# Whole kernel: embedding gather, three CIN layers and the top MLP as one hand-synchronised five-engine pipeline with per-engine loops over groups

A Trainium2 kernel in raw Bass, reviewed for correctness before it was run.

## The reference

~~~python
import numpy as np
import jax
import jax.numpy as jnp
def _softmax(x, axis=-1):
    return jax.nn.softmax(x, axis=axis)
def _gelu(x):
    return jax.nn.gelu(x, approximate=True)
def _silu(x):
    return jax.nn.silu(x)
def _sigmoid(x):
    return jax.nn.sigmoid(x)
def _layernorm(x, axis=-1, eps=1e-05):
    m = jnp.mean(x, axis=axis, keepdims=True)
    v = jnp.var(x, axis=axis, keepdims=True)
    return (x - m) / jnp.sqrt(v + eps)
def _scatter_add(tgt, idx, src, axis=0):
    return tgt.at[idx].add(src)
def _segment_sum(src, seg, n):
    return jax.ops.segment_sum(src, seg, n)
kernel_name = 'mk_dlrm_tower_d1_rec_r8_92a173'
def setup_inputs(seed: int=0):
    np.random.seed(seed)
    _w = jnp.asarray
    def _rec_inputs():
        import jax
        import jax.numpy as jnp
        _tk = jax.random.key(seed)
        dense_ctx = jax.random.normal(jax.random.fold_in(_tk, 190), (1024, 16), jnp.float32)
        ids = jnp.stack([jax.random.randint(jax.random.fold_in(_tk, 200 + f), (1024,), 0, v, jnp.int32) for f, v in enumerate([125000, 125000, 125000, 1000, 125000, 1250, 12500, 12500, 1000, 125000, 1250, 1000, 1000, 1250, 1250, 1250, 125000, 12500, 12500, 125000, 1250, 12500, 1250, 1250, 1250, 1250, 125000, 12500, 125000, 1250, 12500, 125000, 1250, 1000, 125000, 125000, 1250, 1000, 125000])], axis=1)
        tbl_0 = 0.05 * jax.random.normal(jax.random.fold_in(_tk, 500 + 0), (125000, 16), jnp.float32)
        tbl_1 = 0.05 * jax.random.normal(jax.random.fold_in(_tk, 500 + 1), (125000, 16), jnp.float32)
        tbl_2 = 0.05 * jax.random.normal(jax.random.fold_in(_tk, 500 + 2), (125000, 16), jnp.float32)
        tbl_3 = 0.05 * jax.random.normal(jax.random.fold_in(_tk, 500 + 3), (1000, 16), jnp.float32)
        tbl_4 = 0.05 * jax.random.normal(jax.random.fold_in(_tk, 500 + 4), (125000, 16), jnp.float32)
        tbl_5 = 0.05 * jax.random.normal(jax.random.fold_in(_tk, 500 + 5), (1250, 16), jnp.float32)
        tbl_6 = 0.05 * jax.random.normal(jax.random.fold_in(_tk, 500 + 6), (12500, 16), jnp.float32)
        tbl_7 = 0.05 * jax.random.normal(jax.random.fold_in(_tk, 500 + 7), (12500, 16), jnp.float32)
        tbl_8 = 0.05 * jax.random.normal(jax.random.fold_in(_tk, 500 + 8), (1000, 16), jnp.float32)
        tbl_9 = 0.05 * jax.random.normal(jax.random.fold_in(_tk, 500 + 9), (125000, 16), jnp.float32)
        tbl_10 = 0.05 * jax.random.normal(jax.random.fold_in(_tk, 500 + 10), (1250, 16), jnp.float32)
        tbl_11 = 0.05 * jax.random.normal(jax.random.fold_in(_tk, 500 + 11), (1000, 16), jnp.float32)
        tbl_12 = 0.05 * jax.random.normal(jax.random.fold_in(_tk, 500 + 12), (1000, 16), jnp.float32)
        tbl_13 = 0.05 * jax.random.normal(jax.random.fold_in(_tk, 500 + 13), (1250, 16), jnp.float32)
        tbl_14 = 0.05 * jax.random.normal(jax.random.fold_in(_tk, 500 + 14), (1250, 16), jnp.float32)
        tbl_15 = 0.05 * jax.random.normal(jax.random.fold_in(_tk, 500 + 15), (1250, 16), jnp.float32)
        tbl_16 = 0.05 * jax.random.normal(jax.random.fold_in(_tk, 500 + 16), (125000, 16), jnp.float32)
        tbl_17 = 0.05 * jax.random.normal(jax.random.fold_in(_tk, 500 + 17), (12500, 16), jnp.float32)
        tbl_18 = 0.05 * jax.random.normal(jax.random.fold_in(_tk, 500 + 18), (12500, 16), jnp.float32)
        tbl_19 = 0.05 * jax.random.normal(jax.random.fold_in(_tk, 500 + 19), (125000, 16), jnp.float32)
        tbl_20 = 0.05 * jax.random.normal(jax.random.fold_in(_tk, 500 + 20), (1250, 16), jnp.float32)
        tbl_21 = 0.05 * jax.random.normal(jax.random.fold_in(_tk, 500 + 21), (12500, 16), jnp.float32)
        tbl_22 = 0.05 * jax.random.normal(jax.random.fold_in(_tk, 500 + 22), (1250, 16), jnp.float32)
        tbl_23 = 0.05 * jax.random.normal(jax.random.fold_in(_tk, 500 + 23), (1250, 16), jnp.float32)
        tbl_24 = 0.05 * jax.random.normal(jax.random.fold_in(_tk, 500 + 24), (1250, 16), jnp.float32)
        tbl_25 = 0.05 * jax.random.normal(jax.random.fold_in(_tk, 500 + 25), (1250, 16), jnp.float32)
        tbl_26 = 0.05 * jax.random.normal(jax.random.fold_in(_tk, 500 + 26), (125000, 16), jnp.float32)
        tbl_27 = 0.05 * jax.random.normal(jax.random.fold_in(_tk, 500 + 27), (12500, 16), jnp.float32)
        tbl_28 = 0.05 * jax.random.normal(jax.random.fold_in(_tk, 500 + 28), (125000, 16), jnp.float32)
        tbl_29 = 0.05 * jax.random.normal(jax.random.fold_in(_tk, 500 + 29), (1250, 16), jnp.float32)
        tbl_30 = 0.05 * jax.random.normal(jax.random.fold_in(_tk, 500 + 30), (12500, 16), jnp.float32)
        tbl_31 = 0.05 * jax.random.normal(jax.random.fold_in(_tk, 500 + 31), (125000, 16), jnp.float32)
        tbl_32 = 0.05 * jax.random.normal(jax.random.fold_in(_tk, 500 + 32), (1250, 16), jnp.float32)
        tbl_33 = 0.05 * jax.random.normal(jax.random.fold_in(_tk, 500 + 33), (1000, 16), jnp.float32)
        tbl_34 = 0.05 * jax.random.normal(jax.random.fold_in(_tk, 500 + 34), (125000, 16), jnp.float32)
        tbl_35 = 0.05 * jax.random.normal(jax.random.fold_in(_tk, 500 + 35), (125000, 16), jnp.float32)
        tbl_36 = 0.05 * jax.random.normal(jax.random.fold_in(_tk, 500 + 36), (1250, 16), jnp.float32)
        tbl_37 = 0.05 * jax.random.normal(jax.random.fold_in(_tk, 500 + 37), (1000, 16), jnp.float32)
        tbl_38 = 0.05 * jax.random.normal(jax.random.fold_in(_tk, 500 + 38), (125000, 16), jnp.float32)
        _rk = jax.random.fold_in(_tk, 7)
        W_top1 = 0.05 * jax.random.normal(jax.random.fold_in(_tk, 801), (400, 512), jnp.float32)
        W_top2 = 0.0441942 * jax.random.normal(jax.random.fold_in(_tk, 802), (512, 256), jnp.float32)
        W_top3 = 0.0625 * jax.random.normal(jax.random.fold_in(_tk, 803), (256, 1), jnp.float32)
        b_top1 = jnp.zeros((512,), jnp.float32)
        b_top2 = jnp.zeros((256,), jnp.float32)
        return (dense_ctx, ids, tbl_0, tbl_1, tbl_2, tbl_3, tbl_4, tbl_5, tbl_6, tbl_7, tbl_8, tbl_9, tbl_10, tbl_11, tbl_12, tbl_13, tbl_14, tbl_15, tbl_16, tbl_17, tbl_18, tbl_19, tbl_20, tbl_21, tbl_22, tbl_23, tbl_24, tbl_25, tbl_26, tbl_27, tbl_28, tbl_29, tbl_30, tbl_31, tbl_32, tbl_33, tbl_34, tbl_35, tbl_36, tbl_37, tbl_38, W_top1, b_top1, W_top2, b_top2, W_top3)
    dense_ctx, ids, tbl_0, tbl_1, tbl_2, tbl_3, tbl_4, tbl_5, tbl_6, tbl_7, tbl_8, tbl_9, tbl_10, tbl_11, tbl_12, tbl_13, tbl_14, tbl_15, tbl_16, tbl_17, tbl_18, tbl_19, tbl_20, tbl_21, tbl_22, tbl_23, tbl_24, tbl_25, tbl_26, tbl_27, tbl_28, tbl_29, tbl_30, tbl_31, tbl_32, tbl_33, tbl_34, tbl_35, tbl_36, tbl_37, tbl_38, W_top1, b_top1, W_top2, b_top2, W_top3 = _rec_inputs()
    def _L0_rec_setup():
        import jax, jax.numpy as jnp
        import numpy as np
        B, F0, D = (512, 39, 16)
        CIN = [128, 128, 128]
        def _cin_layer(X0, Xi, W, b):
            H = W.shape[0]
            F0_, Fi = (X0.shape[1], Xi.shape[1])
            Wr = W.reshape(H, F0_, Fi)
            return jnp.einsum('hjk,bjd,bkd->bhd', Wr, X0, Xi) + b[None, :, None]
        key = jax.random.key(seed)
        ks = jax.random.split(key, 4)
        x = jax.random.normal(ks[0], (B, F0, D), dtype=jnp.float32)
        fields = [F0] + CIN
        inp = {'embedded_features': x}
        for i in range(len(CIN)):
            cin = F0 * fields[i]
            cout = fields[i + 1]
            kw = jax.random.fold_in(ks[1], i)
            inp[f'W{i}'] = jax.random.normal(kw, (cout, cin), dtype=jnp.float32) / np.sqrt(cin)
            inp[f'b{i}'] = jnp.zeros((cout,), dtype=jnp.float32)
        return inp
    _L0_rec_all = _L0_rec_setup()
    _L0_rec_in = {k: v for k, v in _L0_rec_all.items() if k in ('W0', 'b0', 'W1', 'b1', 'W2', 'b2')}
    del _L0_rec_all
    return {'dense_ctx': dense_ctx, 'ids': ids, 'tbl_0': tbl_0, 'tbl_1': tbl_1, 'tbl_2': tbl_2, 'tbl_3': tbl_3, 'tbl_4': tbl_4, 'tbl_5': tbl_5, 'tbl_6': tbl_6, 'tbl_7': tbl_7, 'tbl_8': tbl_8, 'tbl_9': tbl_9, 'tbl_10': tbl_10, 'tbl_11': tbl_11, 'tbl_12': tbl_12, 'tbl_13': tbl_13, 'tbl_14': tbl_14, 'tbl_15': tbl_15, 'tbl_16': tbl_16, 'tbl_17': tbl_17, 'tbl_18': tbl_18, 'tbl_19': tbl_19, 'tbl_20': tbl_20, 'tbl_21': tbl_21, 'tbl_22': tbl_22, 'tbl_23': tbl_23, 'tbl_24': tbl_24, 'tbl_25': tbl_25, 'tbl_26': tbl_26, 'tbl_27': tbl_27, 'tbl_28': tbl_28, 'tbl_29': tbl_29, 'tbl_30': tbl_30, 'tbl_31': tbl_31, 'tbl_32': tbl_32, 'tbl_33': tbl_33, 'tbl_34': tbl_34, 'tbl_35': tbl_35, 'tbl_36': tbl_36, 'tbl_37': tbl_37, 'tbl_38': tbl_38, 'W_top1': W_top1, 'b_top1': b_top1, 'W_top2': W_top2, 'b_top2': b_top2, 'W_top3': W_top3, 'L0_rec_W0': _L0_rec_in['W0'], 'L0_rec_b0': _L0_rec_in['b0'], 'L0_rec_W1': _L0_rec_in['W1'], 'L0_rec_b1': _L0_rec_in['b1'], 'L0_rec_W2': _L0_rec_in['W2'], 'L0_rec_b2': _L0_rec_in['b2']}
def reference(dense_ctx, ids, tbl_0, tbl_1, tbl_2, tbl_3, tbl_4, tbl_5, tbl_6, tbl_7, tbl_8, tbl_9, tbl_10, tbl_11, tbl_12, tbl_13, tbl_14, tbl_15, tbl_16, tbl_17, tbl_18, tbl_19, tbl_20, tbl_21, tbl_22, tbl_23, tbl_24, tbl_25, tbl_26, tbl_27, tbl_28, tbl_29, tbl_30, tbl_31, tbl_32, tbl_33, tbl_34, tbl_35, tbl_36, tbl_37, tbl_38, W_top1, b_top1, W_top2, b_top2, W_top3, L0_rec_W0, L0_rec_b0, L0_rec_W1, L0_rec_b1, L0_rec_W2, L0_rec_b2):
    import jax
    import jax.numpy as jnp
    def _L0_rec_ref(embedded_features, W0, b0, W1, b1, W2, b2):
        import jax, jax.numpy as jnp
        import numpy as np
        B, F0, D = (512, 39, 16)
        CIN = [128, 128, 128]
        def _cin_layer(X0, Xi, W, b):
            H = W.shape[0]
            F0_, Fi = (X0.shape[1], Xi.shape[1])
            Wr = W.reshape(H, F0_, Fi)
            return jnp.einsum('hjk,bjd,bkd->bhd', Wr, X0, Xi) + b[None, :, None]
        X0 = embedded_features
        Ws = [(W0, b0), (W1, b1), (W2, b2)]
        Xi = X0
        res = []
        for W, b in Ws:
            Xi = _cin_layer(X0, Xi, W, b)
            res.append(Xi.sum(axis=2))
        return jnp.concatenate(res, axis=1)
    e = jnp.stack([tbl_0[ids[:, 0]], tbl_1[ids[:, 1]], tbl_2[ids[:, 2]], tbl_3[ids[:, 3]], tbl_4[ids[:, 4]], tbl_5[ids[:, 5]], tbl_6[ids[:, 6]], tbl_7[ids[:, 7]], tbl_8[ids[:, 8]], tbl_9[ids[:, 9]], tbl_10[ids[:, 10]], tbl_11[ids[:, 11]], tbl_12[ids[:, 12]], tbl_13[ids[:, 13]], tbl_14[ids[:, 14]], tbl_15[ids[:, 15]], tbl_16[ids[:, 16]], tbl_17[ids[:, 17]], tbl_18[ids[:, 18]], tbl_19[ids[:, 19]], tbl_20[ids[:, 20]], tbl_21[ids[:, 21]], tbl_22[ids[:, 22]], tbl_23[ids[:, 23]], tbl_24[ids[:, 24]], tbl_25[ids[:, 25]], tbl_26[ids[:, 26]], tbl_27[ids[:, 27]], tbl_28[ids[:, 28]], tbl_29[ids[:, 29]], tbl_30[ids[:, 30]], tbl_31[ids[:, 31]], tbl_32[ids[:, 32]], tbl_33[ids[:, 33]], tbl_34[ids[:, 34]], tbl_35[ids[:, 35]], tbl_36[ids[:, 36]], tbl_37[ids[:, 37]], tbl_38[ids[:, 38]]], axis=1)
    z = _L0_rec_ref(e, L0_rec_W0, L0_rec_b0, L0_rec_W1, L0_rec_b1, L0_rec_W2, L0_rec_b2)
    z = z.reshape(z.shape[0], -1)
    h = jnp.concatenate([z, dense_ctx], axis=1)
    h = jnp.maximum(h @ W_top1 + b_top1, 0.0)
    h = jnp.maximum(h @ W_top2 + b_top2, 0.0)
    y = h @ W_top3
    return y
_drawn_inputs = setup_inputs
def setup_inputs(seed=0):
    import zlib
    import numpy as np
    out = dict(_drawn_inputs(seed))
    spreads = {'b_top1': (0.0, 0.1),
     'b_top2': (0.0, 0.1),
     'L0_rec_b0': (0.0, 0.1),
     'L0_rec_b1': (0.0, 0.1),
     'L0_rec_b2': (0.0, 0.1)}
    factors = {'tbl_0': 8.0,
     'tbl_1': 5.721,
     'tbl_2': 5.342,
     'tbl_3': 6.964,
     'tbl_4': 8.0,
     'tbl_5': 8.0,
     'tbl_6': 8.0,
     'tbl_7': 6.749,
     'tbl_8': 8.0,
     'tbl_9': 8.0,
     'tbl_10': 8.0,
     'tbl_11': 6.948,
     'tbl_12': 8.0,
     'tbl_13': 8.0,
     'tbl_14': 4.183,
     'tbl_15': 5.748,
     'tbl_16': 8.0,
     'tbl_17': 8.0,
     'tbl_18': 8.0,
     'tbl_19': 5.824,
     'tbl_20': 6.889,
     'tbl_21': 8.0,
     'tbl_22': 8.0,
     'tbl_23': 8.0,
     'tbl_24': 8.0,
     'tbl_25': 7.068,
     'tbl_26': 6.196,
     'tbl_27': 8.0,
     'tbl_28': 8.0,
     'tbl_29': 8.0,
     'tbl_30': 6.558,
     'tbl_31': 6.503,
     'tbl_32': 8.0,
     'tbl_33': 6.402,
     'tbl_34': 8.0,
     'tbl_35': 7.539,
     'tbl_36': 8.0,
     'tbl_37': 6.585,
     'tbl_38': 8.0,
     'L0_rec_W0': 3.026}
    for name, (base, spread) in spreads.items():
        noise = np.random.default_rng([zlib.crc32(name.encode()), seed]).standard_normal(out[name].shape)
        drawn = base * np.exp(spread * noise) if base else spread * noise
        out[name] = jnp.asarray(drawn.astype(out[name].dtype))
    for name, factor in factors.items():
        out[name] = (out[name] * factor).astype(out[name].dtype)
    return out
~~~

## The kernel

A first version; none has passed the check yet.

The kernel gathers 39 embedding fields for 128 samples at a time and runs the CIN in blocks of 32 samples, with each engine on its own program and counting semaphores between them. Layer 0 uses the symmetry of field pairs, so that 20 cyclic shifts replace the 39 by 39 products. Layer 1 is a split float32r matmul whose field weighting is shared by Vector and Scalar and reduced on GpSimd. Layer 2 is needed only summed over the embedding axis, so it becomes pair sums followed by 39 accumulating matmuls, and the top MLP of one group is hidden under the blocks of the next.

~~~python
from contextlib import ExitStack
import numpy as np
import concourse.bass as bass
from concourse import mybir
F32 = mybir.dt.float32
F32R = mybir.dt.float32r
I32 = mybir.dt.int32
U32 = mybir.dt.uint32
ALU = mybir.AluOpType
ACT = mybir.ActivationFunctionType
AX = mybir.AxisListType
P = 128
NF = 39
D = 16
H = 128
B = 1024
GROUP = 128
GROUPS = B // GROUP
BLOCK = 32
BLOCKS = GROUP // BLOCK
COLS = BLOCK * D
TILE = P // D
TILES = BLOCK // TILE
PAIRS = TILES // 2
CHUNKS = 10
STEPS = PAIRS * CHUNKS
SHIFTS = NF // 2 + 1
ROWS0 = 3 * NF
CHUNKS0 = -(-SHIFTS // 3)
LO = 64
SELK = LO + NF
NP2 = NF + 1
FIELDS = [range(4 * c, min(4 * c + 4, NF)) for c in range(CHUNKS)]
ACT_CHUNKS = (3, 7)
TERMS = sum(len(FIELDS[c]) for c in ACT_CHUNKS)
DVE_UPTO, ACT_UPTO = [0], [0]
for c, f in enumerate(FIELDS):
    DVE_UPTO.append(DVE_UPTO[-1] + 2 * len(f) * (c not in ACT_CHUNKS))
    ACT_UPTO.append(ACT_UPTO[-1] + 2 * len(f) * (c in ACT_CHUNKS))
PER_PAIR = DVE_UPTO[-1]
GATHERS = 8
def rows0(c):
    return NF * min(3, SHIFTS - 3 * c)
def build(nc, t):
    ctx = ExitStack()
    with ctx:
        def sb(name, shape, dt=F32):
            return ctx.enter_context(nc.sbuf_tensor(name, shape, dt))
        def ps(name, shape):
            return ctx.enter_context(nc.psum_tensor(name, shape, F32))
        def sem(name):
            return ctx.enter_context(nc.semaphore(name))
        w1_hi = sb("w1_hi", [P, NF, H], F32R)
        w1_lo = sb("w1_lo", [P, NF, H], F32R)
        w2 = sb("w2", [P, NF, H])
        w0 = sb("w0", [ROWS0, CHUNKS0, H])
        w0_mirror = sb("w0_mirror", [ROWS0, CHUNKS0, H])
        pick_raw = sb("pick_raw", [SELK, CHUNKS0, ROWS0])
        pick = sb("pick", [SELK, CHUNKS0, ROWS0], F32R)
        ident = sb("ident", [P, P])
        own_row = sb("own_row", [P, TILE])
        bias0 = sb("bias0", [P, 1])
        bias1 = sb("bias1", [P, H])
        bias2 = sb("bias2", [P, 1])
        bias2_sum = sb("bias2_sum", [P, 1])
        wt1 = sb("wt1", [P, 3, 512])
        wt1_dense = sb("wt1_dense", [D, 512])
        wt2 = sb("wt2", [P, 4, 256])
        wt3 = sb("wt3", [P, 2])
        bt1 = sb("bt1", [P, 4])
        bt2 = sb("bt2", [P, 2])
        ids = sb("ids", [P, NF], I32)
        gathered = sb("gathered", [P, NF, D])
        e_rows = sb("e_rows", [P, D, ROWS0])
        x0 = sb("x0", [ROWS0, COLS])
        x0_split = sb("x0_split", [SELK, COLS], F32R)
        x0_t = [sb(f"x0_t{i}", [P, TILES, NF]) for i in range(2)]
        x0_blocks = [sb(f"x0_blocks{i}", [P, TILES, NP2, TILE]) for i in range(2)]
        prods = [sb(f"prods{i}", [ROWS0, COLS]) for i in range(2)]
        x1 = sb("x1", [P, COLS])
        x1_hi = [sb(f"x1_hi{i}", [P, COLS], F32R) for i in range(2)]
        x1_lo = [sb(f"x1_lo{i}", [P, COLS], F32R) for i in range(2)]
        terms = [[sb(f"terms{i}{q}", [P, TERMS + 1, H]) for q in range(2)] for i in range(2)]
        pair_sums = sb("pair_sums", [P, NP2, GROUP])
        w1_raw = pair_sums
        z0 = sb("z0", [P, GROUP])
        z_top = sb("z_top", [P, 3, GROUP])
        dense = sb("dense", [D, GROUP])
        h1 = sb("h1", [P, 4, GROUP])
        h2 = sb("h2", [P, 2, GROUP])
        y = sb("y", [1, GROUP])
        part = [[ps(f"part{i}{q}", [P, 512]) for q in range(2)] for i in range(2)]
        ps_pick = ps("ps_pick", [P, 512])
        ps_x1 = ps("ps_x1", [P, 512])
        ps_misc = ps("ps_misc", [P, 512])
        ps_top = ps("ps_top", [P, 512])
        s_w1 = sem("w1_loaded")
        s_w0 = sem("w0_loaded")
        s_const = sem("constants_loaded")
        s_top_w = sem("top_weights_loaded")
        s_ids = sem("ids_loaded")
        s_gathered = sem("tables_gathered")
        s_zeroed = sem("x0_split_zeroed")
        s_w1hi = sem("w1_hi_ready")
        s_w1lo = sem("w1_lo_ready")
        s_w0sum = sem("w0_folded")
        s_pick_r = sem("pick_ready")
        s_b2 = sem("bias2_sum_ready")
        s_ones = sem("own_row_columns_ready")
        s_erows = sem("e_rows_ready")
        s_turned = sem("x0_turned")
        s_x0 = sem("x0_ready")
        s_x0hi = sem("x0_hi_ready")
        s_x0lo = sem("x0_lo_ready")
        s_turned_t = sem("x0_t_turned")
        s_x0t = sem("x0_t_ready")
        s_blocks = sem("x0_blocks_ready")
        s_picked = sem("x0_picked")
        s_prods = sem("products_ready")
        s_l0 = sem("layer0_matmuls")
        s_x1 = sem("x1_ready")
        s_x1hi = sem("x1_hi_ready")
        s_x1lo = sem("x1_lo_ready")
        s_z0 = sem("z0_ready")
        s_part = sem("part_full")
        s_acc = sem("vector_terms_added")
        s_term = sem("scalar_terms_ready")
        s_tree = sem("gpsimd_sums")
        s_x2 = sem("x2_ready")
        s_p2 = sem("pair_sums_done")
        s_p2out = sem("pair_sums_stored")
        s_ztop = sem("z_top_copies")
        s_z2 = sem("z2_done")
        s_z2out = sem("z2_stored")
        s_dense = sem("dense_loaded")
        s_h1 = sem("h1_done")
        s_h1out = sem("h1_stored")
        s_h2 = sem("h2_done")
        s_h2out = sem("h2_stored")
        s_y = sem("y_done")
        s_yout = sem("y_copied")
        s_stored = sem("y_written")
        s_met = sem("transposes_begun")
        s_begun = sem("gathers_begun")
        def at(eng, s, count):
            if not isinstance(count, int) or count > 0:
                eng.wait_ge(s, count)
        def tile(q, n):
            return slice((2 * n + q) * P, (2 * n + q + 1) * P)
        block = ctx.enter_context(nc.Block())
        @block.sync
        def _(sp):
            sp.dma_start(ids[:], t["ids"][0:GROUP, :]).then_inc(s_ids, 16)
            sp.dma_start(ident[:], t["ident"]).then_inc(s_const, 16)
            sp.dma_start(own_row[:], t["own_row"]).then_inc(s_const, 16)
            sp.dma_start(pick_raw[:], t["pick"]).then_inc(s_const, 16)
            sp.dma_start(bias0[:], t["b0"]).then_inc(s_const, 16)
            sp.dma_start(bias1[:], t["b1"].to_broadcast([P, H])).then_inc(s_const, 16)
            sp.dma_start(bias2[:], t["b2"]).then_inc(s_const, 16)
            sp.dma_start(w1_raw[:, 0:NF, :], t["w1"]).then_inc(s_w1, 16)
            sp.dma_start(w0[:], t["w0"]).then_inc(s_w0, 16)
            sp.dma_start(w0_mirror[:], t["w0_mirror"]).then_inc(s_w0, 16)
            sp.dma_start(w2[:], t["w2"]).then_inc(s_top_w, 16)
            sp.dma_start(wt1[:], t["wt1"]).then_inc(s_top_w, 16)
            sp.dma_start(wt1_dense[:], t["wt1_dense"]).then_inc(s_top_w, 16)
            sp.dma_start(wt2[:], t["wt2"]).then_inc(s_top_w, 16)
            sp.dma_start(wt3[:], t["wt3"]).then_inc(s_top_w, 16)
            sp.dma_start(bt1[:], t["bt1"]).then_inc(s_top_w, 16)
            sp.dma_start(bt2[:], t["bt2"]).then_inc(s_top_w, 16)
            def group(g, first, last):
                if not last:
                    at(sp, s_gathered, (g + 1) * NF * 16)
                    sp.dma_start(ids[:], t["ids"][bass.ds((g + 1) * GROUP, GROUP), :]).then_inc(s_ids, 16)
                if not first:
                    at(sp, s_h1, g)
                sp.dma_start(dense[:], t["dense"][:, bass.ds(g * GROUP, GROUP)]).then_inc(s_dense, 16)
                if not first:
                    at(sp, s_yout, g)
                    sp.dma_start(t["y"][:, bass.ds((g - 1) * GROUP, GROUP)], y[:]).then_inc(s_stored, 16)
            group(0, True, False)
            with sp.Fori(1, GROUPS - 1) as g:
                group(g, False, False)
            group(GROUPS - 1, False, True)
            at(sp, s_yout, GROUPS)
            sp.dma_start(t["y"][:, B - GROUP:B], y[:]).then_inc(s_stored, 16)
            at(sp, s_stored, 16 * GROUPS)
        @block.gpsimd
        def _(pool):
            def gather(fields):
                for f in fields:
                    pool.indirect_dma_start(
                        out=gathered[:, f, :], out_offset=None, in_=t[f"tbl_{f}"],
                        in_offset=bass.IndirectOffsetOnAxis(ap=ids[:, f:f + 1].bitcast(U32), axis=0),
                    ).then_inc(s_gathered, 16)
            def spread(par, m):
                at(pool, s_x0t, m + 1)
                at(pool, s_p2, TILES * (m - 1))
                for i in range(TILES):
                    ins = pool.tensor_tensor(
                        x0_blocks[par][:, i, 0:NF, :],
                        x0_t[par][:, i, :].unsqueeze(2).to_broadcast([P, NF, TILE]),
                        own_row[:].unsqueeze(1).to_broadcast([P, NF, TILE]), ALU.mult)
                ins.then_inc(s_blocks, 1)
            def sums(u, i):
                k = 6 * u
                for q, x in enumerate(terms[i]):
                    at(pool, s_term, 2 * TERMS * u + ACT_UPTO[ACT_CHUNKS[-1] + 1] - 4 * (1 - q))
                    pool.tensor_tensor(x[:, 0:4, :], x[:, 0:4, :], x[:, 4:8, :], ALU.add).then_inc(s_tree, 1)
                for q, x in enumerate(terms[i]):
                    at(pool, s_tree, k + 1 + q)
                    pool.tensor_tensor(x[:, 0:2, :], x[:, 0:2, :], x[:, 2:4, :], ALU.add).then_inc(s_tree, 1)
                for q, x in enumerate(terms[i]):
                    at(pool, s_tree, k + 3 + q)
                    pool.tensor_tensor(x[:, 0, :], x[:, 0, :], x[:, 1, :], ALU.add).then_inc(s_tree, 1)
                for q, x in enumerate(terms[i]):
                    at(pool, s_acc, PER_PAIR * (u + 1) - 1 + q)
                    at(pool, s_tree, k + 5 + q)
                    pool.tensor_tensor(x[:, 0, :], x[:, 0, :], x[:, TERMS, :], ALU.add).then_inc(s_x2, 1)
            pool.memset(x0_split[:].bitcast(F32), 0.0).then_inc(s_zeroed, 1)
            at(pool, s_ids, 16)
            gather(range(NF))
            at(pool, s_const, 16 * 6)
            for par in range(2):
                for i in range(TILES):
                    pool.tensor_copy(x0_blocks[par][:, i, NF, :], own_row[:]).then_inc(s_ones, 1)
            spread(0, 0)
            def group(g, last):
                for blk in range(BLOCKS):
                    n = BLOCKS * g + blk
                    if not (last and blk == BLOCKS - 1):
                        spread((blk + 1) % 2, n + 1)
                    for p in range(PAIRS):
                        i = PAIRS * blk + p
                        if not last and i * GATHERS < NF:
                            if i == 0:
                                at(pool, s_ids, 16 * (g + 2))
                                at(pool, s_erows, g + 1)
                                pool.sem_inc(s_begun, 1)
                            gather(range(i * GATHERS, min(NF, (i + 1) * GATHERS)))
                        sums(PAIRS * n + p, p)
            group(0, False)
            with pool.Fori(1, GROUPS - 1) as g:
                group(g, False)
            group(GROUPS - 1, True)
        @block.scalar
        def _(act):
            def erows(g):
                at(act, s_gathered, (g + 1) * NF * 16)
                at(act, s_turned, BLOCKS * g)
                act.activation(e_rows[:].rearrange("p d (r j) -> p d r j", r=3),
                               gathered[:].rearrange("p j d -> p d j").unsqueeze(2).to_broadcast([P, D, 3, NF]),
                               ACT.Copy).then_inc(s_erows, 1)
            def store_x0(m):
                at(act, s_turned, m + 1)
                at(act, s_x0lo, m)
                at(act, s_prods, CHUNKS0 * m)
                src = ps_misc[0:ROWS0, :].rearrange("p (d b) -> p b d", d=D)
                act.activation(x0[:].rearrange("p (b d) -> p b d", d=D), src, ACT.Copy).then_inc(s_x0, 1)
                act.activation(x0_split[0:NF, :].rearrange("p (b d) -> p b d", d=D), src[0:NF],
                               ACT.Copy).then_inc(s_x0hi, 1)
            def store_x0t(par, m):
                at(act, s_turned_t, m + 1)
                act.activation(x0_t[par][:].rearrange("p i j -> p (i j)"), ps_misc[:, 0:TILES * NF],
                               ACT.Copy).then_inc(s_x0t, 1)
            def store_x1(par, m):
                at(act, s_l0, CHUNKS0 * (m + 1))
                at(act, s_z0, m)
                act.activation(x1_hi[par][:], ps_x1[:], ACT.Identity, bias=bias0[:]).then_inc(s_x1hi, 1)
                act.activation(x1[:], ps_x1[:], ACT.Identity, bias=bias0[:]).then_inc(s_x1, 1)
            def store_pair_sums(i, col):
                at(act, s_p2, i + 1)
                act.activation(pair_sums[:, :, bass.ds(col, TILE)],
                               ps_misc[:, 0:NP2 * TILE].rearrange("p (j b) -> p j b", b=TILE),
                               ACT.Copy).then_inc(s_p2out, 1)
            def multiply(v, c, p, par):
                for q in range(2):
                    at(act, s_part, 2 * v + 1 + q)
                    for n, j in enumerate(FIELDS[c]):
                        act.activation(terms[p][q][:, ACT_UPTO[c] // 2 + n, :], part[c % 2][q][:, n * H:(n + 1) * H],
                                       ACT.Copy, scale=x0_t[par][:, 2 * p + q, j:j + 1]).then_inc(s_term, 1)
            def store_z1(g):
                at(act, s_p2out, (g + 1) * GROUP // TILE)
                act.activation(z_top[:, 1, :], pair_sums[:, NF, :], ACT.Copy).then_inc(s_ztop, 1)
            def store_z2(g):
                at(act, s_z2, g + 1)
                act.activation(z_top[:, 2, :], ps_top[:, 0:GROUP], ACT.Identity,
                               bias=bias2_sum[:]).then_inc(s_z2out, 1)
            def store_h1(g):
                at(act, s_h1, g + 1)
                for i in range(4):
                    act.activation(h1[:, i, :], ps_top[:, i * GROUP:(i + 1) * GROUP], ACT.Relu,
                                   bias=bt1[:, i:i + 1]).then_inc(s_h1out, 1)
            def store_h2(g):
                at(act, s_h2, g + 1)
                for i in range(2):
                    act.activation(h2[:, i, :], ps_top[:, i * GROUP:(i + 1) * GROUP], ACT.Relu,
                                   bias=bt2[:, i:i + 1]).then_inc(s_h2out, 1)
            def store_y(g):
                at(act, s_y, g + 1)
                at(act, s_stored, 16 * g)
                act.activation(y[:], ps_top[0:1, 0:GROUP], ACT.Copy).then_inc(s_yout, 1)
            at(act, s_const, 16 * 6)
            act.activation(pick[:], pick_raw[:], ACT.Copy).then_inc(s_pick_r, 1)
            act.mul(bias2_sum[:], bias2[:], float(D)).then_inc(s_b2, 1)
            at(act, s_b2, 1)
            at(act, s_w1, 16)
            act.activation(w1_hi[:], w1_raw[:, 0:NF, :], ACT.Copy).then_inc(s_w1hi, 1)
            erows(0)
            at(act, s_zeroed, 1)
            store_x0(0)
            store_x0t(0, 0)
            store_x1(0, 0)
            def group(g, first, last):
                for blk in range(BLOCKS):
                    n = BLOCKS * g + blk
                    more = not (last and blk == BLOCKS - 1)
                    for s in range(STEPS):
                        p, c = divmod(s, CHUNKS)
                        if c in ACT_CHUNKS:
                            multiply(STEPS * n + s, c, p, blk % 2)
                        if s == 0 and more:
                            store_x0(n + 1)
                        if s in (3, 4) and not (first and blk == 0):
                            col = (BLOCK * blk - BLOCK + (s - 1) * TILE) % GROUP
                            store_pair_sums(TILES * n - 5 + s, col)
                        if s == 5 and more:
                            store_x0t((blk + 1) % 2, n + 1)
                        if s == 5 and blk == 0 and not first:
                            store_z1(g - 1)
                        if s == 16 and more:
                            store_x1((blk + 1) % 2, n + 1)
                        if s in (17, 18):
                            store_pair_sums(TILES * n + s - 17, BLOCK * blk + (s - 17) * TILE)
                        if s == 10 and blk == 2 and not last:
                            erows(g + 1)
                        if s == 6 and blk == 3:
                            at(act, s_z0, n + 1)
                            if not first:
                                at(act, s_h1, g)
                            act.activation(z_top[:, 0, :], z0[:], ACT.Copy).then_inc(s_ztop, 1)
                        if not first:
                            if blk == 0 and s == 16:
                                store_z2(g - 1)
                            if blk == 1 and s == 11:
                                store_h1(g - 1)
                            if blk == 2 and s == 11:
                                store_h2(g - 1)
                            if blk == 3 and s == 8:
                                store_y(g - 1)
            group(0, True, False)
            with act.Fori(1, GROUPS - 1) as g:
                group(g, False, False)
            group(GROUPS - 1, False, True)
            for q in range(2):
                store_pair_sums(B // TILE - 2 + q, GROUP - (2 - q) * TILE)
            store_z1(GROUPS - 1)
            store_z2(GROUPS - 1)
            store_h1(GROUPS - 1)
            store_h2(GROUPS - 1)
            store_y(GROUPS - 1)
        @block.vector
        def _(dve):
            def split_x0(m):
                at(dve, s_x0, m + 1)
                at(dve, s_x0hi, m + 1)
                dve.tensor_tensor(x0_split[LO:LO + NF, :], x0[0:NF, :], x0_split[0:NF, :].bitcast(F32),
                                  ALU.subtract).then_inc(s_x0lo, 1)
            def product(m, c):
                k = CHUNKS0 * m + c
                at(dve, s_picked, k + 1)
                at(dve, s_l0, k - 1)
                r = rows0(c)
                dve.tensor_tensor(prods[c % 2][0:r, :], ps_pick[0:r, :], x0[0:r, :], ALU.mult).then_inc(s_prods, 1)
            def split_x1(par, m):
                at(dve, s_x1, m + 1)
                at(dve, s_x1hi, m + 1)
                dve.tensor_tensor(x1_lo[par][:], x1[:], x1_hi[par][:].bitcast(F32),
                                  ALU.subtract).then_inc(s_x1lo, 1)
            def sum_x1(m, col):
                dve.tensor_reduce(z0[:, bass.ds(col, BLOCK)], x1[:].rearrange("p (b d) -> p b d", d=D),
                                  AX.X, ALU.add).then_inc(s_z0, 1)
            def add_terms(u, c, p, par):
                k = PER_PAIR * u + DVE_UPTO[c]
                for n, j in enumerate(FIELDS[c]):
                    for q in range(2):
                        if n == 0:
                            at(dve, s_part, 2 * (CHUNKS * u + c) + 1 + q)
                        if c or n:
                            at(dve, s_acc, k + 2 * n + q - 1)
                        total = terms[p][q][:, TERMS, :]
                        dve.scalar_tensor_tensor(
                            out=total, in0=part[c % 2][q][:, n * H:(n + 1) * H],
                            scalar=x0_t[par][:, 2 * p + q, j:j + 1], in1=total if c or n else bias1[:],
                            op0=ALU.mult, op1=ALU.add).then_inc(s_acc, 1)
            at(dve, s_w0, 32)
            dve.tensor_tensor(w0[:], w0[:], w0_mirror[:], ALU.add).then_inc(s_w0sum, 1)
            at(dve, s_w1hi, 1)
            dve.tensor_tensor(w1_lo[:], w1_raw[:, 0:NF, :], w1_hi[:].bitcast(F32), ALU.subtract).then_inc(s_w1lo, 1)
            at(dve, s_zeroed, 1)
            split_x0(0)
            for c in range(CHUNKS0):
                product(0, c)
            split_x1(0, 0)
            sum_x1(0, 0)
            at(dve, s_const, 16 * 6)
            at(dve, s_x0t, 1)
            def group(g, last):
                for blk in range(BLOCKS):
                    n = BLOCKS * g + blk
                    more = not (last and blk == BLOCKS - 1)
                    for s in range(STEPS):
                        p, c = divmod(s, CHUNKS)
                        if c not in ACT_CHUNKS:
                            add_terms(PAIRS * n + p, c, p, blk % 2)
                        if not more:
                            continue
                        if s == 1:
                            split_x0(n + 1)
                        if s in range(2, 2 + 2 * CHUNKS0, 2):
                            product(n + 1, s // 2 - 1)
                        if s == 17:
                            split_x1((blk + 1) % 2, n + 1)
                        if s == 18:
                            if blk == BLOCKS - 1:
                                at(dve, s_ztop, 2 * g + 1)
                            sum_x1(n + 1, BLOCK * ((blk + 1) % BLOCKS))
            group(0, False)
            with dve.Fori(1, GROUPS - 1) as g:
                group(g, False)
            group(GROUPS - 1, True)
        @block.tensor
        def _(pe):
            def turn_x0(blk, m):
                at(pe, s_erows, m // BLOCKS + 1 if isinstance(m, int) else erow_count[0])
                at(pe, s_x0t, m)
                at(pe, s_p2out, TILES * (m - 1) - 2)
                pe.sem_inc(s_met, 1)
                r = slice(BLOCK * blk, BLOCK * (blk + 1))
                for d in range(D):
                    ins = pe.transpose(ps_misc[0:ROWS0, d * BLOCK:(d + 1) * BLOCK], e_rows[r, d, :], ident[r, r])
                ins.then_inc(s_turned, 1)
            def turn_x0t(m):
                at(pe, s_x0, m + 1)
                at(pe, s_x0hi, m + 1)
                at(pe, s_p2out, TILES * (m - 1))
                pe.sem_inc(s_met, 1)
                for i in range(TILES):
                    ins = pe.transpose(ps_misc[:, i * NF:(i + 1) * NF], x0[0:NF, i * P:(i + 1) * P],
                                       ident[0:NF, 0:NF])
                ins.then_inc(s_turned_t, 1)
            def pick_rows(m, c):
                at(pe, s_prods, CHUNKS0 * m + c)
                r = rows0(c)
                pe.matmul(ps_pick[0:r, :], pick[:, c, 0:r], x0_split[:, :], start=True,
                          stop=True).then_inc(s_picked, 1)
            def layer0(m, c):
                at(pe, s_prods, CHUNKS0 * m + c + 1)
                if c == 0:
                    at(pe, s_x1, m)
                r = rows0(c)
                pe.matmul(ps_x1[:], w0[0:r, c, :], prods[c % 2][0:r, :], start=(c == 0),
                          stop=(c == CHUNKS0 - 1)).then_inc(s_l0, 1)
            def layer1(u, c, p, par):
                w = len(FIELDS[c]) * H
                f = slice(FIELDS[c][0], FIELDS[c][-1] + 1)
                c2, u2 = (c - 2) % CHUNKS, u - (c < 2)
                for q in range(2):
                    if c2 in ACT_CHUNKS:
                        at(pe, s_term, 2 * TERMS * u2 + ACT_UPTO[c2 + 1] - 4 * (1 - q))
                    else:
                        at(pe, s_acc, PER_PAIR * u2 + DVE_UPTO[c2 + 1] - 1 + q)
                    out = part[c % 2][q][:, 0:w]
                    hi = x1_hi[par][:, tile(q, p)]
                    lo = x1_lo[par][:, tile(q, p)]
                    pe.matmul(out, hi, w1_hi[:, f, :], start=True, stop=False)
                    pe.matmul(out, hi, w1_lo[:, f, :], start=False, stop=False)
                    if c == 0 and p == 0 and q == 0:
                        at(pe, s_x1lo, u // PAIRS + 1 if isinstance(u, int) else block_count[0])
                    pe.matmul(out, lo, w1_hi[:, f, :], start=False, stop=True).then_inc(s_part, 1)
            def sum_pairs(i, par, k, p, q, m):
                at(pe, s_x2, i + 1)
                at(pe, s_p2out, i)
                pe.matmul(ps_misc[:, 0:NP2 * TILE], terms[p][q][:, 0, :],
                          x0_blocks[par][:, k, :, :].rearrange("p j b -> p (j b)"), start=True,
                          stop=True).then_inc(s_p2, 1)
            def z2(g, js):
                if js[0] == 0:
                    at(pe, s_p2out, (g + 1) * GROUP // TILE)
                    at(pe, s_yout, g)
                for j in js:
                    ins = pe.matmul(ps_top[:, 0:GROUP], w2[:, j, :], pair_sums[:, j, :], start=(j == 0),
                                    stop=(j == NF - 1))
                if js[-1] == NF - 1:
                    ins.then_inc(s_z2, 1)
            def top1(g, i, last):
                if i == 0:
                    at(pe, s_z2out, g + 1)
                    at(pe, s_ztop, 2 * g + 2)
                    at(pe, s_dense, 16 * (g + 1))
                out = ps_top[:, i * GROUP:(i + 1) * GROUP]
                for k in range(3):
                    pe.matmul(out, wt1[:, k, i * P:(i + 1) * P], z_top[:, k, :], start=(k == 0), stop=False)
                ins = pe.matmul(out, wt1_dense[:, i * P:(i + 1) * P], dense[:], start=False, stop=True)
                if i == 3:
                    ins.then_inc(s_h1, 1)
            def top2(g, i):
                if i == 0:
                    at(pe, s_h1out, 4 * (g + 1))
                for k in range(4):
                    ins = pe.matmul(ps_top[:, i * GROUP:(i + 1) * GROUP], wt2[:, k, i * P:(i + 1) * P],
                                    h1[:, k, :], start=(k == 0), stop=(k == 3))
                if i == 1:
                    ins.then_inc(s_h2, 1)
            def top3(g):
                at(pe, s_h2out, 2 * (g + 1))
                for k in range(2):
                    ins = pe.matmul(ps_top[0:1, 0:GROUP], wt3[:, k:k + 1], h2[:, k, :], start=(k == 0),
                                    stop=(k == 1))
                ins.then_inc(s_y, 1)
            erow_count = [1]
            block_count = [1]
            at(pe, s_const, 16 * 6)
            turn_x0(0, 0)
            turn_x0t(0)
            at(pe, s_pick_r, 1)
            at(pe, s_x0lo, 1)
            at(pe, s_w0sum, 1)
            for c in range(CHUNKS0):
                pick_rows(0, c)
                layer0(0, c)
            at(pe, s_x1hi, 1)
            at(pe, s_w1lo, 1)
            at(pe, s_top_w, 16 * 7)
            Z2_STEP = 4
            def group(g, first, last):
                for blk in range(BLOCKS):
                    n = BLOCKS * g + blk
                    more = not (last and blk == BLOCKS - 1)
                    par, nxt = blk % 2, (blk + 1) % 2
                    erow_count[0] = g + 1 + (blk + 1) // BLOCKS
                    block_count[0] = n + 1
                    for s in range(STEPS):
                        p, c = divmod(s, CHUNKS)
                        layer1(PAIRS * n + p, c, p, par)
                        if s == 0 and more:
                            turn_x0((blk + 1) % BLOCKS, n + 1)
                        if s == 2 and more:
                            at(pe, s_x0lo, n + 2)
                        if s in range(2, 2 + 2 * CHUNKS0, 2) and more:
                            pick_rows(n + 1, s // 2 - 1)
                        if s in range(4, 4 + 2 * CHUNKS0, 2) and more:
                            layer0(n + 1, s // 2 - 2)
                        if s in (3, 4) and not (first and blk == 0):
                            if s == 3 and more:
                                at(pe, s_x0, n + 2)
                                at(pe, s_x0hi, n + 2)
                            sum_pairs(TILES * n - 5 + s, nxt, s - 1, 1, s - 3, n - 1)
                        if s == 5 and more:
                            turn_x0t(n + 1)
                        if s in (17, 18):
                            if s == 17:
                                at(pe, s_blocks, n + 1)
                                if more:
                                    at(pe, s_x0t, n + 2)
                            sum_pairs(TILES * n + s - 17, par, s - 17, 0, s - 17, n)
                        if not first:
                            if blk == 0 and 6 <= s < 16:
                                z2(g - 1, range((s - 6) * Z2_STEP, min(NF, (s - 5) * Z2_STEP)))
                            if blk == 1 and s in (3, 5, 7, 9):
                                top1(g - 1, (s - 3) // 2, last)
                            if blk == 2 and s in (5, 7):
                                top2(g - 1, (s - 5) // 2)
                            if blk == 3 and s == 5:
                                top3(g - 1)
                    if more:
                        at(pe, s_x1hi, n + 2)
            group(0, True, False)
            with pe.Fori(1, GROUPS - 1) as g:
                group(g, False, False)
            group(GROUPS - 1, False, True)
            g = GROUPS - 1
            for q in range(2):
                sum_pairs(B // TILE - 2 + q, 1, 2 + q, 1, q, 0)
            z2(g, range(NF))
            for i in range(4):
                top1(g, i, True)
            for i in range(2):
                top2(g, i)
            top3(g)
def kernel(**inputs):
    import concourse.bacc as bacc
    from concourse.bass_utils import run_bass_kernel_spmd as run
    x = {k: np.asarray(v) for k, v in inputs.items()}
    first = np.tile(np.arange(NF), 3 * CHUNKS0)
    shift = np.repeat(np.arange(3 * CHUNKS0), NF)
    second = (first + shift) % NF
    W0 = x["L0_rec_W0"].reshape(H, NF, NF)
    used = (shift < SHIFTS)[:, None]
    w0 = np.where(used, W0[:, first, second].T, np.float32(0))
    mirror = np.where(used & (shift > 0)[:, None], W0[:, second, first].T, np.float32(0))
    def chunks0(a):
        return a.reshape(CHUNKS0, ROWS0, H).transpose(1, 0, 2)
    pick = np.zeros((SELK, CHUNKS0 * ROWS0), np.float32)
    cols = np.arange(CHUNKS0 * ROWS0)
    pick[second, cols] = 1
    pick[LO + second, cols] = 1
    arrays = {
        "ids": x["ids"],
        "dense": x["dense_ctx"].T,
        "ident": np.eye(P, dtype=np.float32),
        "own_row": np.repeat(np.eye(TILE, dtype=np.float32), D, axis=0),
        "pick": pick.reshape(SELK, CHUNKS0, ROWS0),
        "w0": chunks0(w0),
        "w0_mirror": chunks0(mirror),
        "w1": x["L0_rec_W1"].reshape(H, NF, H).transpose(2, 1, 0),
        "w2": x["L0_rec_W2"].reshape(H, NF, H).transpose(2, 1, 0),
        "b0": x["L0_rec_b0"].reshape(H, 1),
        "b1": x["L0_rec_b1"].reshape(1, H),
        "b2": x["L0_rec_b2"].reshape(H, 1),
        "wt1": x["W_top1"][:3 * P].reshape(3, P, 512).transpose(1, 0, 2),
        "wt1_dense": x["W_top1"][3 * P:],
        "wt2": x["W_top2"].reshape(4, P, 256).transpose(1, 0, 2),
        "wt3": x["W_top3"].reshape(2, P).T,
        "bt1": x["b_top1"].reshape(4, P).T,
        "bt2": x["b_top2"].reshape(2, P).T,
    }
    arrays.update({f"tbl_{f}": x[f"tbl_{f}"] for f in range(NF)})
    nc = bacc.Bacc("TRN2", target_bir_lowering=False, num_devices=1)
    given, t = {}, {}
    for name, a in arrays.items():
        a = np.ascontiguousarray(a)
        given[f"in_{name}"] = a
        t[name] = nc.dram_tensor(f"in_{name}", a.shape, mybir.dt.from_np(a.dtype), kind="ExternalInput").ap()
    t["y"] = nc.dram_tensor("out_y", (1, B), F32, kind="ExternalOutput").ap()
    build(nc, t)
    r = run(nc, [given], core_ids=[0])
    return r.results[0]["out_y"].reshape(B, 1)
~~~

## The check

The check is the build for the chip, then a run in the instruction-level simulator with its race detector on. The run must end, and the outputs must be finite and agree with the reference within bounds. The ways it can end:

A. it passes
B. a data race: two accesses to the same memory (SBUF, PSUM or DRAM) that nothing orders, a PSUM bank conflict among them
C. a semaphore race: a wait that different increments can meet, or an increment or clear that is not ordered with a wait and can change what the wait sees
D. deadlock or hang: instructions wait on each other for ever, whether the build finds the cycle, the simulator stops, or the run times out
E. NaN or inf turns up in an output or on the way
F. wrong values: finite, but they differ from the reference by more than the check allows
G. a read of memory that was never written or still holds another tile's data, or an access out of bounds
H. the build refuses the kernel: no space, an operand or instruction that the hardware rules do not allow, or a check of the builder such as low-precision accumulation
I. the chip stops the program with an error

## The review, before the run

**Space.** The SBUF tensors come to about 172 KB per partition. PSUM uses four `part` banks plus `ps_pick`, `ps_x1`, `ps_misc` and `ps_top`, exactly eight.

**`ps_misc`** carries the most risk, with three kinds of PE write.
- In block n the order is `turn_x0(n+1)`, pair sums 4n-2 and 4n-1, `turn_x0t(n+1)`, then pair sums 4n and 4n+1.
- `turn_x0` waits for `s_p2out` at 4n-2, exactly the stores made so far.
- Step 3 waits for both `s_x0` and `s_x0hi` at n+2. `turn_x0t` waits for `s_p2out` at 4n. Step 17 waits for `s_x0t` at n+2.
- Scalar drains in the same order. Safe.

**`part`.** Chunk c waits for the consumer of chunk c-2.
- Vector gives 62 increments per pair with q innermost, so `DVE_UPTO[c2 + 1] - 1 + q` is right.
- Scalar runs q outermost, so `- 4 * (1 - q)` is right.
- For u=0 and c<2 the counts are at most 0 and are skipped.

**`prods`.** `CHUNKS0` is 7, so chunk 6 and the next block's chunk 0 share `prods[0]`. There `at(dve, s_l0, k - 1)` is one short. It is covered because `pick_rows(n+1, 0)` follows `layer0(n, 6)` in PE order and the product waits on `s_picked`.

**`terms`.** Rewrites by Vector and Scalar wait on `s_part`. PE issued those matmuls after the `sum_pairs` that waited on `s_x2` for the previous use (steps 17/18 for p=0, 3/4 for p=1). The `s_tree` counts are 6 per pair and match. Vector's accumulator wait covers the write two instructions back.

**`x0`, `x0_split`.** `store_x0(m)` waits for `s_turned`, `s_x0lo` and all 7m products, which covers the pick, split and transpose readers. Rows 39–63 are zeroed before use.

**`x0_t`, `x0_blocks`.** The chain `s_acc`, `s_x2`, `s_p2out`, `turn_x0t` precedes the overwrite two blocks later. `spread(m)` waits for `s_p2` at 4(m-1). Nobody waits on `s_ones`, but the later `s_blocks` increment comes from the same in-order engine.

**`x1`, `z0`, `z_top`.** `s_z0` at m guards `x1`, `s_ztop` at 2g+1 guards `z0`, and `s_h1` at g guards `z_top`.

**`pair_sums`** also holds raw W1. PE waits for `s_w1lo` before anything can lead to a store. `z2(g-1)` ends at step 15, before the `sum_pairs` of step 17 that releases the next store.

**DMA.** `ids` is reloaded after all 624(g+1) gather counts. New gathers wait for `s_ids` and `s_erows`, so no later gather can satisfy an earlier wait. `dense` and `y` have the same closed handshake. The constant counts are 6 and 7 transfers, as waited.

**Deadlock.** Each wait in block n was followed to its producer: ACT 16 to PE 16 to DVE 14, DVE 17 to ACT 16, PE 17 to Pool to ACT 7 and DVE 9, ACT 10 to the gathers of block 2. No cycle appears, and the tail counts (128, 16, 8) close.

**Layout and numerics.** Shifts 0–19 cover each unordered field pair once, and chunk 6 uses 78 rows. W1 and W2 are transposed to [k, j, h]. The layer 2 bias is multiplied by 16. Split products keep hi·hi, hi·lo and lo·hi. Groups in `ps_top` are opened one after another, so a `start` that clears the bank's written bits (the Trainium skill, PSUM page) spoils no open sum.

**Least trusted** is what the builder accepts:
- `(g + 1) * GROUP // TILE` divides a runtime value, while `erow_count` and `block_count` avoid such a division elsewhere.
- `memset(x0_split[:].bitcast(F32), 0.0)` writes a float32r matmul operand as plain fp32.
- Transposes read rows starting at partition 96. The Trainium skill's TensorE page lists 96 among the legal row tiles.
- `w1_hi[:, f, :]` has two free dimensions against a flat output.

None of these is shown to be refused.

Chances: A 0.60, B 0.08, C 0.03, D 0.04, E 0.01, F 0.05, G 0.02, H 0.16, I 0.01.

Forecast: A

## The result

The version passed the check.

## Why

The pass shows that the build accepted the kernel, that the race detector stayed quiet, and that the outputs agreed. No run with a part removed is shown, so each link below is read from the code, and every slip named is not run.

**`ps_misc`.** One bank holds the turned x0, the turned x0_t and the pair sums. In block n, `turn_x0(n+1)` waits for `at(pe, s_p2out, TILES * (m - 1) - 2)`, which is 4n-2, the pair sums stored by then. At step 3 PE waits for `s_x0` and `s_x0hi` at n+2, because Scalar reads the bank twice in `store_x0`. `turn_x0t` waits for `s_p2out` at 4n, and step 17 waits for `s_x0t` at n+2. PE already has that order by then: at step 2 it waits for `s_x0lo` at n+2, which `split_x0` raises after waiting for both, so the step 3 waits repeat it.

**`prods`.** Seven chunks alternate over two buffers, so chunk 6 and the next block's chunk 0 share `prods[0]`. For chunk 0, `at(dve, s_l0, k - 1)` is one short of what that reuse needs. A semaphore chain supplies the rest:
- `store_x1` for block m-1 waits for `at(act, s_l0, CHUNKS0 * (m + 1))`, which is 7m there.
- Scalar runs `store_x0(m)` after it and raises `s_x0`.
- Vector's `split_x0(m)` waits for that before `product(m, 0)`.

Two more orders cover the same reuse. Vector runs `split_x1` for block m-1 before `product(m, 0)`, and it waits for the `s_x1` that the same `store_x1` raises. PE order through `s_picked` covers it too.

**`part`.** A bank belongs to one reader per chunk, and PE waits for the reader of chunk c-2. Vector alternates q innermost, so `DVE_UPTO[c2 + 1] - 1 + q` is the last read of each half. Scalar runs q outermost, so four increments separate the halves. Ten chunks is even, so parity holds across pairs. Using Vector's formula for a Scalar chunk would delay q=0 but would not race; using Scalar's formula for a Vector chunk would free the q=0 bank too early.

**`terms`.** Tile index i is 4n+2p+q, and `at(pe, s_x2, i + 1)` matches GpSimd's order of final adds. The sums for p=1 run at steps 3 and 4 of the next block, before that buffer is rewritten from step 10.

**`x0_t` and `x0_blocks`.** The rewrite of `x0_t` two blocks later follows `turn_x0t`, whose `s_p2out` wait implies every reader of the older block has finished. `spread` waits for `s_p2` at 4(m-1), exactly the last use of its buffer. It increments only on its fourth multiply. That suffices because the same engine issues all four and each core works on its own partitions.

**`pair_sums` as `w1_raw`.** PE waits for `s_w1lo` before any pair sum, and no store precedes one.

**Gathers.** New gathers wait for `s_ids` and `s_erows`, so `s_gathered` reaches 624(g+1) only when all of group g has landed.

**Values.** The memset covers rows 39 to 63 of `x0_split`. Without it those rows would be NaN in the simulator, and a zero in `pick` would not mask them. Layer 1 keeps three of the four split products and drops only lo·lo.

The evidence does not settle how wide the numeric margin is, or which of these orders over `prods` the race detector relied on.

## On a chip

The pass does not show how float32r matmuls round on silicon, and nothing shown compares the two. The Trainium skill's PSUM page says two engines meeting in one bank and quadrant raise an error and can corrupt data rather than stall. By the code every such pair is ordered by a semaphore, but that has not been run on a chip.

## The review in hindsight

The forecast was right. What decided it was following `ps_misc` through one block with numbers, then closing `part`, `terms` and `x0_t` with counts rather than by resemblance.

The review also noticed that the `prods` wait is "one short" at the block boundary. It closed this with "`pick_rows(n+1, 0)` follows `layer0(n, 6)` in PE order". That holds, since matmuls complete in program order. It did not name the cover by semaphores that the code also has: `store_x1` waits for all of its block's layer 0 matmuls before it raises the `s_x1` that `split_x1` needs and before Scalar goes on to the `store_x0` that Vector needs.

The largest doubt, 0.16 on a refused build, went to the runtime floor division, the bitcast memset, the partition 96 transposes and the two-dimensional moving operand. The pass shows that all four were accepted. The review had already said none was shown to be refused, so keeping A ahead was sound.

## What to carry to other kernels

When two buffers alternate over an odd number of steps per block, work out the wait at the block boundary separately, because a formula that fits inside the block can be one short there. If it is short, look for a chain of other waits that supplies the missing order, and name each link before calling the code safe. When several kinds of data share one PSUM bank, write down its uses in the writer's order and match each new write to the last read by number, counting every read instruction.
